# A change to a kernel

A Trainium2 kernel in Tile. Each change is traced through the code before it is run; then its result is given, and at the end why.

## The inputs

The reference program's inputs, by name, type and shape:

~~~text
L0_attn_x: float32 [8, 512, 256]
L0_attn_ln_gamma: float32 [256]
L0_attn_ln_beta: float32 [256]
L0_attn_W_in: float32 [1024, 256]
L0_attn_conv_w: float32 [512, 1, 4]
L0_attn_conv_b: float32 [512]
L0_attn_W_out: float32 [256, 512]
L0_attn_A: float32 [16, 16]
L0_attn_Bm: float32 [16, 512]
L0_attn_Cm: float32 [16, 512]
L0_ffn_w1: float32 [8, 256, 1024]
L0_ffn_b1: float32 [8, 1024]
L0_ffn_w2: float32 [8, 1024, 256]
L0_ffn_b2: float32 [8, 256]
L0_ffn_wr: float32 [256, 8]
L0_ffn_br: float32 [8]
L0_c: float32 [8, 256]
L0_wmod: float32 [256, 1536]
~~~

## The kernel

This version passes the check below. Parts that the changes do not touch are left out, as marked.

~~~python
from contextlib import ExitStack, contextmanager
from itertools import count as count_from
import concourse.bass as bass
import concourse.tile as tile
from concourse import mybir
from concourse.masks import make_identity
from concourse.bass_types import dram_disjoint_views
from concourse._compat import with_exitstack
FP = mybir.dt.float32
I32 = mybir.dt.int32
AF = mybir.ActivationFunctionType
ALU = mybir.AluOpType
AX = mybir.AxisListType
PSUM = bass.MemoryType.PSUM
DRAM = bass.MemoryType.DRAM
P = 128
EPS = 1e-5
BLK = 256
OWN = 260
PAR = {}
_at = 0
for _name, _n in (
# ... lines 23 to 27 left out
NPAR = _at
class Plan:
    QUEUES = {"tensor": "PE", "vector": "DVE", "scalar": "ACT", "gpsimd": "POOL", "sync": "SP"}
    REACH = {"PE": 0.35, "DVE": 0.2, "ACT": 0.25, "POOL": 0.3, "SP": 2.2}
    class Engine:
        def __init__(self, plan, name):
            self.plan, self.name = plan, name
        def __getattr__(self, op):
            if op.isupper():
                return getattr(getattr(self.plan.nc, self.name), op)
            return lambda *a, **k: self.plan.add(self.name, op, a, k)
    def __init__(self, tc, last=None):
        self.tc, self.nc = tc, tc.nc
        self.free = {q: last.free[q] if last else 0.0 for q in self.REACH}
        self.ops, self.touched, self.tiles = [], {}, {}
        self.due, self.also, self.pairing = 0.0, ([], []), 0
        for name in self.QUEUES:
            setattr(self, name, self.Engine(self, name))
    @contextmanager
    def wanting(self, tiles=(), done=()):
        was, self.also = self.also, (list(tiles), list(done))
        yield
        self.also = was
    @contextmanager
    def side_by_side(self):
        self.pairing = len(self.ops) + 1
        yield
        self.pairing = 0
    @staticmethod
    def region(ap):
        t = ap.tensor
        row = 1
        for n in t.shape[1:]:
            row *= n
        if ap.space == DRAM:
            return t, (0, 1), (ap.offset, ap.offset + 1 + sum((n - 1) * s for s, n in ap.ap))
        p, c = divmod(ap.offset, row)
        return t, (p, p + ap.ap[0][1]), (c, c + 1 + sum((n - 1) * s for s, n in ap.ap[1:]))
    @staticmethod
    def length(queue, op, outs, ins):
        size = 1
        for ap in outs + ins:
# ... lines 70 to 82 left out
        if "dma" in op:
            return 1.3 if queue == "POOL" else 0.4
        if queue == "DVE":
            if op == "bn_stats":
                return 0.41
            if op in ("bn_aggr", "max"):
                return 0.17
            return 0.16 if size < 64 else (0.15 if op == "scalar_tensor_tensor" else 0.12) + 0.0011 * size
        if queue == "ACT":
            return 0.2 + 0.0015 * size if op != "copy" else 0.1 + 0.00095 * size
        return 1.2 if size < 64 else 0.1 + 0.0023 * size
    def call(self, name, fn, outs, ins, length):
        me = dict(
            i=len(self.ops), queue=self.QUEUES[name], calls=[fn], due=self.due,
            before=set(), after=set(), uses=set(), length=length,
            size=0, out=None, pairing=0, indirect=False,
        )
        self.ops.append(me)
        for ap in outs:
            n = 4
            for _, c in ap.ap:
                n *= c
            me["size"] += n
        self.enter(me, [(ap, False) for ap in ins] + [(ap, True) for ap in outs])
    def add(self, name, op, args, kw):
        queue = self.QUEUES[name]
        out = kw["out"] if "out" in kw else args[0]
        ins = []
        for v in [*args, *kw.values()]:
            v = getattr(v, "ap", None) if isinstance(v, bass.IndirectOffsetOnAxis) else v
            if isinstance(v, bass.AP) and v is not out:
                ins.append(v)
        if op == "matmul":
            ins = [kw["lhsT"], kw["rhs"]]
        length = self.length(queue, op, [out], ins)
        last = self.ops[-1] if self.ops else None
        small = queue == "PE" and (ins[0].shape[0] < P or ins[0].shape[-1] < P)
        if queue == "PE" and last and last["queue"] == "PE" and (
            last["out"] == out.tensor.name or (self.pairing and last["pairing"] == self.pairing)
        ):
            me = last
            me["calls"].append(lambda: getattr(getattr(self.nc, name), op)(*args, **kw))
            me["length"] += 0.05 if self.pairing else length
        else:
            me = dict(
                i=len(self.ops), queue=queue, due=self.due,
                calls=[lambda: getattr(getattr(self.nc, name), op)(*args, **kw)],
                before=set(), after=set(), uses=set(), length=length + (0.3 if small else 0.0),
                size=0, out=out.tensor.name, pairing=self.pairing,
            )
            self.ops.append(me)
        if op == "activation":
            me["table"] = {AF.Gelu: 1, AF.Silu: 2, AF.Tanh: 2}.get(args[2] if len(args) > 2 else None)
        if "dma" in op:
            me["size"] = 4
            for _, n in out.ap:
                me["size"] *= n
            me["indirect"] = "indirect" in op
        self.enter(me, [(a, False) for a in ins + self.also[1]] + [(out, True)])
    def enter(self, me, accesses):
        for ap, write in accesses:
# ... lines 144 to 155 left out
        for j in me["before"]:
            self.ops[j]["after"].add(me["i"])
    def order(self):
        ops = self.ops
        for o in reversed(ops):
            for j in o["after"]:
                a = ops[j]
                o["due"] = min(o["due"], a["due"] - a["length"] - self.reach(o))
        missing = [len(o["before"]) for o in ops]
        ready = {q: [] for q in self.REACH}
        start = [0.0] * len(ops)
        for o in ops:
            if not o["before"]:
                ready[o["queue"]].append(o)
        free = self.free
        left = {n: len(users) for n, (_, users) in self.tiles.items()}
        slots, turn, held, wire = {}, {}, set(), 0.0
        for n, (t, _) in self.tiles.items():
            slots.setdefault(t.tag, [0.0] * (t.bufs or t.tag_meta.bufs))
            if t._space != PSUM:
                turn.setdefault(t.tag, []).append(n)
        done = [0.0] * len(ops)
        order, table = [], 2
        def may(o):
            at, need = start[o["i"]], {}
            for n in o["uses"] - held:
                need.setdefault(self.tiles[n][0].tag, []).append(n)
            for tag, names in need.items():
                if tag in turn and not set(names) <= set(turn[tag][: len(names)]):
                    return None
                if len(slots[tag]) < len(names):
                    return None
                at = max(at, sorted(slots[tag])[len(names) - 1])
            return at
        while len(order) < len(ops):
            best = None
            for q, l in ready.items():
                for o in l:
                    at = may(o)
                    if at is None:
                        continue
                    at = max(at, free[q])
                    if o.get("table") not in (None, table):
                        at += 1.3
                    if best is None or (at, o["due"]) < best[:2]:
                        best = (at, o["due"], o)
            assert best is not None, "no buffer for any instruction that could be next"
            at, _, o = best
            table = o.get("table") or table
            for n in o["uses"] - held:
                held.add(n)
                if self.tiles[n][0].tag in turn:
                    turn[self.tiles[n][0].tag].remove(n)
                slots[self.tiles[n][0].tag].remove(min(slots[self.tiles[n][0].tag]))
            ready[o["queue"]].remove(o)
            free[o["queue"]] = at + o["length"]
            end = at + o["length"]
            if o["size"]:
                if o["indirect"]:
                    end += 9.0
                else:
                    wire = max(wire, end) + o["size"] / 300e3
                    end = wire
            done[o["i"]] = end
            o["at"] = at
            order.append(o)
            for n in o["uses"]:
                if o["i"] in self.tiles[n][1]:
                    self.tiles[n][1].discard(o["i"])
                    left[n] -= 1
                    o_end = end + self.reach(o)
                    t = self.tiles[n][0]
                    self.ends = getattr(self, "ends", {})
# ... lines 229 to 237 left out
        return sorted(order, key=lambda o: (o["at"], o["i"]))
    def reach(self, o):
        return 2.2 if o["size"] else self.REACH[o["queue"]]
    def emit(self):
        E = mybir.EngineType
        order = self.order()
        with self.tc.manual_schedule(engines={E.PE, E.DVE, E.Activation, E.Pool, E.SP}):
            for o in order:
                for fn in o["calls"]:
                    fn()
# ... lines 248 to 263 left out
):
    nc = tc.nc
    B, L, D = x.shape
    DI = w_outT.shape[0]
    DS = cm.shape[0]
    E, _, FF = w1.shape
    TAPS = 4
    KD = D // P
    KI = DI // P
    KF = FF // P
    NT = L // P
    STEPS = L.bit_length() - 1
    TOK = B * L
    NB = TOK // P
    JB = BLK // P
    FEW, NEARLY = 6, 4
    assert (FEW * NT - E) // 2 + 1 >= NEARLY
    NPAIR, NSING = TOK // BLK - NEARLY, E - 1
    NSLOT = NPAIR + NSING
    assert 1 << STEPS == L and D == 2 * P
    cpool = ctx.enter_context(tc.tile_pool(name="const", bufs=1))
    dpool = ctx.enter_context(tc.tile_pool(name="scratch", bufs=1, space=DRAM))
    ident = cpool.tile([P, P], FP, name="ident")
    make_identity(nc, ident)
    plan = Plan(tc)
    chip, nc = nc, plan
    nc.due = 1e6
    nhalf = cpool.tile([P, NT], FP, name="nhalf")
    nc.gpsimd.memset(nhalf, -0.5)
    prio = cpool.tile([P, E], FP, name="prio")
    for e in range(E):
        nc.gpsimd.memset(prio[:, e : e + 1], float(E - e))
    pt = cpool.tile([P, NPAR], FP, name="pt")
    nc.sync.dma_start(out=pt, in_=par)
    def view(name, pattern=None, **kw):
        lo, hi = PAR[name]
        v = pt[:, lo:hi]
        return v.rearrange(pattern, **kw) if pattern else v
# ... lines 302 to 307 left out
    at = cpool.tile([DS, STEPS, 2, DS], FP, name="at")
    brt = cpool.tile([P, E], FP, name="brt")
    lower = cpool.tile([P, P], FP, name="lower")
# ... lines 311 to 315 left out
    ones = cpool.tile([P, P], FP, name="ones")
    nc.gpsimd.memset(ones, 1.0)
    tok = cpool.tile([P, NB], I32, name="tok")
    nc.gpsimd.iota(tok, pattern=[[P, NB]], base=0, channel_multiplier=1)
    seen = cpool.tile([P, E], FP, name="seen")
# ... lines 321 to 323 left out
    run = cpool.tile([1, E], FP, name="run")
    sl_at = cpool.tile([1, 4, NSLOT], FP, name="sl_at")
# ... lines 326 to 333 left out
    ex_at = cpool.tile([1, 2, 2 * E], FP, name="ex_at")
# ... lines 335 to 337 left out
    NIDS = E * TOK + BLK
    ROW = OWN + 3 * D
    ids_d = dpool.tile([NIDS, 1], I32, name="ids_d")
    id_views = dram_disjoint_views(ids_d, NB)
    xp_d = dpool.tile([TOK + BLK, ROW], FP, name="xp_d")
    fill = cpool.tile([P, NIDS // P], I32, name="fill")
# ... lines 344 to 346 left out
    epool = ctx.enter_context(tc.tile_pool(name="early", bufs=1))
    xg0 = epool.tile([P, JB, ROW], FP, name="xg0", tag="xg0")
    zero = xg0[:, 0, :]
    nc.vector.memset(zero, 0.0)
    ids = epool.tile([P, NEARLY + NSLOT, JB], I32, name="ids")
    taken = epool.tile([1, E], FP, name="taken")
    modT = cpool.tile([P, 6, B], FP, name="modT")
    mod_d = dpool.tile([B, 3 * D], FP, name="mod_d")
    modb_d = dpool.tile([B, 3 * D], FP, name="modb_d")
    CH, SP = 4, 32
    NC = L // CH
    SPAN = (8, 4, 4)
    assert SPAN[0] * SPAN[1] * SPAN[2] == NC
    with tc.tile_pool(name="wa", bufs=1) as wa, tc.tile_pool(
        name="a3", bufs=3
    ) as a3, tc.tile_pool(
        name="a2", bufs=2
    ) as a2, tc.tile_pool(
        name="rowp", bufs=2
    ) as rowp, tc.tile_pool(
        name="sm", bufs=4
    ) as sm, tc.tile_pool(name="ps_t", bufs=2, space=PSUM) as ps_t, tc.tile_pool(
        name="ps_x", bufs=3, space=PSUM
    ) as ps_x, tc.tile_pool(name="ps_s", bufs=1, space=PSUM) as ps_s, tc.tile_pool(
        name="ps_o", bufs=2, space=PSUM
    ) as ps_o:
        def load_x(b):
            xt = a3.tile([P, NT, D], FP, name="xt")
            nc.sync.dma_start(out=xt, in_=x[b].rearrange("(n p) d -> p n d", p=P))
            return xt
        wmh = []
        for half in range(2):
            w = epool.tile([P, KD, 3 * D], FP, name=f"wm{half}", tag="w8", bufs=2)
# ... lines 380 to 386 left out
        wi = wa.tile([P, KD, 2 * DI], FP, name="wi")
# ... lines 388 to 390 left out
        cmt = wa.tile([DS, DI], FP, name="cmt")
        nc.sync.dma_start(out=cmt, in_=cm)
        nc.sync.dma_start(out=brt, in_=br.partition_broadcast(P))
        wo = wa.tile([P, KI, D], FP, name="wo")
# ... lines 395 to 398 left out
        wxo = epool.tile([P, 2, KI * D], FP, name="wxo", tag="gl0")
        ct = wa.tile([P, KD, B], FP, name="ct")
        nc.scalar.activation(ct, cT, AF.Tanh, scale=0.5)
        sT = wa.tile([P, KD, B], FP, name="sT")
        nc.vector.scalar_tensor_tensor(sT, ct, 1.0, cT, ALU.add, ALU.mult)
        nc.vector.tensor_scalar(sT, sT, 0.5, None, ALU.mult)
        def three(dst, lhs, half, rows_):
            w = wmh[half]
            pm = ps_x.tile([rows_, 2 * D], FP, name=f"pm{half}_{rows_}", tag="px")
            pg = ps_x.tile([rows_, D], FP, name=f"pg{half}_{rows_}", tag="px")
# ... lines 409 to 420 left out
            gate = sm.tile([P, D], FP, name="gate", bufs=1)[0:rows_, :]
            nc.vector.tensor_copy(gate, pg)
            mag = sm.tile([P, D], FP, name="mag", bufs=1)[0:rows_, :]
# ... lines 424 to 427 left out
        s0 = wa.tile([P, KD, P], FP, name="s0")
        nc.vector.tensor_copy(s0, sT[:, :, 0:1].to_broadcast([P, KD, P]))
        bc0 = a3.tile([P, 3, D], FP, name="bc0", tag="bc")
        three(bc0, s0, 0, P)
        def vectors():
            for half, to in ((0, mod_d), (1, modb_d)):
                mod = wa.tile([B, 3, D], FP, name=f"mod{half}", tag="mod")
                three(mod, sT, half, B)
                nc.sync.dma_start(out=to, in_=mod.rearrange("b i d -> b (i d)"))
            pf = ps_o.tile([P, 6, B], FP, name="pf", tag="po")
# ... lines 438 to 448 left out
            mT = wa.tile([P, KD, B], FP, name="mT")
# ... lines 450 to 453 left out
            rw = wa.tile([P, KD, 2, B, E], FP, name="rw")
            rg = wa.tile([P, KD, B, E], FP, name="rg")
# ... lines 456 to 466 left out
            psc = ps_s.tile([P, 2, B, E], FP, name="psc", tag="ps")
# ... lines 468 to 473 left out
            rsum = wa.tile([P, 2, B, E], FP, name="rsum")
# ... lines 475 to 480 left out
            for k in range(KD):
                pw2 = ps_t.tile([P, DI], FP, name=f"pw2_{k}", tag="tp")
# ... lines 483 to 487 left out
            pr = ps_s.tile([P, KI, B, E], FP, name="pr", tag="ps")
# ... lines 489 to 496 left out
            wr2 = wa.tile([P, KI, B, E], FP, name="wr2")
            nc.vector.tensor_copy(wr2, pr)
            return rw, rsum, wr2
        def states():
            for j in range(STEPS - 1):
                pa = ps_s.tile([DS, 2, DS], FP, name="pa", tag="ps")
                for s in range(2):
                    nc.tensor.matmul(
                        pa[:, s], lhsT=at[:, j, 1 - s], rhs=at[:, j, s], start=True, stop=True
                    )
                nc.vector.tensor_copy(at[:, j + 1], pa)
            i16 = ident[0:DS, 0:DS]
            a3t = wa.tile([DS, DS], FP, name="a3t")
            pa3 = ps_s.tile([DS, DS], FP, name="pa3", tag="ps")
            nc.tensor.matmul(pa3, lhsT=at[:, 0, 1], rhs=at[:, 1, 0], start=True, stop=True)
            nc.vector.tensor_copy(a3t, pa3)
            power = [i16, at[:, 0, 0], at[:, 1, 0], a3t, at[:, 2, 0]]
            lt = wa.tile([DS, CH, P], FP, name="lt")
            nc.vector.memset(lt, 0.0)
            for i in range(CH):
                for j in range(i + 1):
                    nc.vector.tensor_copy(lt[:, i, j * SP : j * SP + DS], power[i - j])
                nc.vector.tensor_copy(lt[:, i, DS : 2 * DS], power[i + 1])
            cs = wa.tile([P, CH, DI], FP, name="cs")
            for i in range(CH):
                pq = ps_x.tile([P, DI], FP, name=f"pq_{i}", tag="px")
                nc.tensor.matmul(pq, lhsT=lt[:, i, :], rhs=cmt, start=True, stop=True)
                nc.scalar.copy(cs[:, i, :], pq)
            more = wa.tile([DS, 6, DS], FP, name="more")
            pmo = ps_s.tile([DS, 5, DS], FP, name="pmo", tag="ps")
            for i, (l, r) in enumerate((
                (at[:, 3, 0], at[:, 2, 1]), (at[:, 4, 0], at[:, 2, 1]), (at[:, 4, 0], at[:, 3, 1]),
                (at[:, 6, 1], at[:, 5, 0]), (at[:, 8, 1], at[:, 7, 0]),
            )):
                nc.tensor.matmul(pmo[:, i], lhsT=l, rhs=r, start=True, stop=True)
            nc.vector.tensor_copy(more[:, 0:5], pmo)
            pm28 = ps_s.tile([DS, DS], FP, name="pm28", tag="ps")
            nc.tensor.matmul(pm28, lhsT=at[:, 4, 0], rhs=more[:, 0], start=True, stop=True)
            nc.vector.tensor_copy(more[:, 5], pm28)
            back = [i16, at[:, 2, 1], at[:, 3, 1], more[:, 0], at[:, 4, 1], more[:, 1], more[:, 2],
                    more[:, 5]]
            pw1 = ps_s.tile([P, SPAN[0], DS], FP, name="pw1", tag="ps")
            for g in range(SPAN[0]):
                nc.tensor.matmul(pw1[:, g], lhsT=lt[:, CH - 1, :], rhs=back[g], start=True, stop=True)
            wb = wa.tile([P, SPAN[0], 2 * DS], FP, name="wb")
            nc.vector.memset(wb, 0.0)
            nc.vector.tensor_copy(wb[:, :, DS:], pw1)
            gaps = [at[:, 5, 0], at[:, 6, 0], more[:, 3], at[:, 7, 0], at[:, 8, 0], more[:, 4]]
            lx = wa.tile([DS, len(gaps), 2 * DS], FP, name="lx")
            nc.vector.memset(lx, 0.0)
            for j, m in enumerate(gaps):
                nc.vector.tensor_copy(lx[:, j, DS:], m)
            ix = wa.tile([DS, 2 * DS], FP, name="ix")
            nc.vector.memset(ix, 0.0)
            nc.vector.tensor_copy(ix[:, DS:], i16)
            pm2 = ps_s.tile([2 * DS, len(gaps), 2 * DS], FP, name="pm2", tag="ps")
            for j in range(len(gaps)):
                nc.tensor.matmul(pm2[:, j], lhsT=lx[:, j, :], rhs=ix, start=True, stop=True)
            lm = wa.tile([2 * DS, len(gaps), 2 * DS], FP, name="lm")
            nc.vector.tensor_copy(lm, pm2)
            wx = wxo[:, 1].rearrange("p (j d) -> p j d", j=KI)
            for g in range(KI // 2):
                pw = ps_t.tile([P, 2, D], FP, name="pw", tag="tp")
                for i in range(2):
                    for k in range(KD):
                        nc.tensor.transpose(
                            pw[:, i, k * P : (k + 1) * P],
                            wi[:, k, (2 * g + i) * P : (2 * g + i + 1) * P], ident,
                        )
                nc.scalar.copy(wx[:, 2 * g : 2 * g + 2, :], pw)
            bw = wa.tile([P, KD, SP], FP, name="bw")
            nc.vector.memset(bw, 0.0)
            pb = ps_s.tile([P, KD, DS], FP, name="pb", tag="ps")
            for k in range(KD):
                for j in range(KI):
                    nc.tensor.matmul(
                        pb[:, k], lhsT=wx[:, j, k * P : (k + 1) * P], rhs=bmT[:, j, :],
                        start=(j == 0), stop=(j == KI - 1),
                    )
            nc.vector.tensor_copy(bw[:, :, 0:DS], pb)
            return cs, wb, lm, bw
        def stats(src, b, which, rs=None, nm=None):
            mv = sm.tile([P, NT, 2], FP, name=f"mv{which}_{b}", tag=f"mv{which}", bufs=2)
            for n in range(NT):
                st = sm.tile([P, nc.vector.BN_STATS_DIM], FP, name=f"st{which}_{b}_{n}", tag=f"st{which}")
                nc.vector.bn_stats(st, src[:, n, :])
                nc.vector.bn_aggr(mv[:, n, :], st)
            ve = sm.tile([P, NT], FP, name=f"ve{which}_{b}", tag=f"ve{which}", bufs=2)
            nc.vector.tensor_scalar(ve, mv[:, :, 1], EPS, None, ALU.add)
            if rs is None:
                rs = sm.tile([P, NT], FP, name=f"rs{which}_{b}", tag=f"rs{which}", bufs=2)
                nm = sm.tile([P, NT], FP, name=f"nm{which}_{b}", tag=f"nm{which}", bufs=2)
            nc.gpsimd.tensor_tensor(rs, ve, nhalf, ALU.pow)
            nc.vector.scalar_tensor_tensor(nm, mv[:, :, 0], -1.0, rs, ALU.mult, ALU.mult)
            return rs, nm
        def normed(dst, src, rs, nm):
            for n in range(NT):
                nc.scalar.activation(
                    dst[:, n, :], src[:, n, :], AF.Identity,
                    bias=nm[:, n : n + 1], scale=rs[:, n : n + 1],
                )
        def rows(v):
            return v.unsqueeze(1).to_broadcast([P, NT, D])
        def rows_(v):
            return v.unsqueeze(1).to_broadcast([P, NT, E])
        def to_features(dst, src, scale, shift, name):
            for k in range(KD):
                tp = ps_t.tile([P, L], FP, name=f"tp_{name}_{k}", tag="tp")
# ... lines 605 to 615 left out
        def project(xnT, b, chunk):
            px = ps_x.tile([P, L], FP, name=f"px_{b}_{chunk}", tag="px")
            for k in range(KD):
                nc.tensor.matmul(
                    px, lhsT=wi[:, k, chunk * P : (chunk + 1) * P], rhs=xnT[:, k, :],
                    start=(k == 0), stop=(k == KD - 1),
                )
            return px
        def stage_norm(b):
            xt = xts.pop(b)
            if b == 0:
                bc = bc0
            else:
                bc = a3.tile([P, 3, D], FP, name="bc")
                nc.sync.dma_start(
                    out=bc, in_=mod_d[b].rearrange("(i d) -> i d", d=D).partition_broadcast(P)
                )
            if b + 2 < B:
                xts[b + 2] = load_x(b + 2)
            xn = a2.tile([P, NT, D], FP, name="xn")
            normed(xn, xt, *stats(xt, b, 0))
            h = a3.tile([P, NT, D], FP, name="h")
            nc.vector.tensor_tensor(h, xn, rows(bc[:, 1, :]), ALU.mult)
            nc.vector.tensor_tensor(h, h, rows(bc[:, 0, :]), ALU.add)
            normed(xn, h, *stats(h, b, 1))
            xnT = a3.tile([P, KD, L], FP, name="xnT")
            to_features(
                xnT, xn, lambda k: gamma[:, k : k + 1], lambda k: beta[:, k : k + 1], f"a{b}"
            )
            return dict(b=b, xt=xt, bc=bc, h=h, xnT=xnT)
        def stage_base(t):
            b, xt, bc, h = (t[k] for k in ("b", "xt", "bc", "h"))
            base = h
            nc.gpsimd.tensor_tensor(base, base, rows(bc[:, 2, :]), ALU.mult)
            nc.gpsimd.tensor_tensor(base, base, xt, ALU.add)
            wb_ = a2.tile([P, KI, D + E], FP, name="wb_")
            nc.gpsimd.tensor_tensor(
                wb_[:, :, 0:D], wo, bc[:, 2, :].unsqueeze(1).to_broadcast([P, KI, D]), ALU.mult
            )
            nc.gpsimd.tensor_copy(wb_[:, :, D:], wr2[:, :, b, :])
            baseT = a2.tile([P, KD, L], FP, name="baseT")
            to_features(baseT, base, None, None, f"b{b}")
            t.update(base=base, wb_=wb_, baseT=baseT)
        def stage_conv(t):
            b, xnT = t["b"], t["xnT"]
            pv = ps_s.tile([P, NC], FP, name=f"pv_{b}", tag="ps")
            v = a3.tile([P, NC], FP, name="v")
            with nc.wanting([v]):
                for i in range(CH):
                    for k in range(KD):
                        nc.tensor.matmul(
                            pv[i * SP : (i + 1) * SP, :], lhsT=bw[:, k, :],
                            rhs=xnT[:, k, :].rearrange("p (c i) -> p i c", i=CH)[:, i, :],
                            start=(k == 0), stop=(k == KD - 1),
                        )
            nc.vector.tensor_copy(v, pv)
            ca = v[0:SP, :]
            lo, at_lm = 1, 0
            for step, span in enumerate(SPAN):
                pd = ps_s.tile([SP, NC], FP, name=f"pd_{b}_{step}", tag="ps")
                far = range(1, 1 + span) if step == 0 else range(lo, lo * span, lo)
                for i, gap in enumerate(far):
                    nc.tensor.matmul(
                        pd[:, gap:], lhsT=wb[:, i, :] if step == 0 else lm[:, at_lm, :],
                        rhs=(v if step == 0 else ca)[:, : NC - gap],
                        start=(i == 0), stop=(i == len(far) - 1),
                    )
                    at_lm += step > 0
                gap = far[0]
                nc.vector.tensor_tensor(ca[:, gap:], ca[:, gap:], pd[:, gap:], ALU.add)
                lo *= span
            sv = a2.tile([P, KI, L], FP, name="sv")
            for j in range(KI):
                u = a2.tile([P, TAPS - 1 + L], FP, name="u", bufs=4)
                nc.gpsimd.memset(u[:, 0 : TAPS - 1], 0.0)
                cv = sv[:, j, :]
                with nc.wanting([u, sv]):
                    px = project(xnT, b, j)
                nc.scalar.copy(u[:, TAPS - 1 :], px)
                nc.scalar.activation(
                    cv, px, AF.Identity, bias=cb_[:, j : j + 1], scale=cw[:, j, TAPS - 1 : TAPS]
                )
                for tap in range(TAPS - 2, -1, -1):
                    nc.vector.scalar_tensor_tensor(
                        cv, u[:, tap : tap + L], cw[:, j, tap : tap + 1], cv,
                        ALU.mult, ALU.add,
                    )
                nc.scalar.activation(cv, cv, AF.Silu)
            t.update(v=v, sv=sv)
        def stage_out(t):
# ... lines 706 to 709 left out
            for j in range(KI):
                tz = a3.tile([P, L], FP, name=f"tz_{b}_{j}", tag="tz")
# ... lines 712 to 714 left out
                pc = ps_x.tile([P, L], FP, name=f"pc_{b}_{j}", tag="px")
# ... lines 716 to 725 left out
            xr = rowp.tile([P, NT, OWN], FP, name="xr")
            x1 = xr[:, :, 0:D]
            lg = sm.tile([P, NT, E], FP, name="lg")
            for n in range(NT):
                po = ps_o.tile([P, D + E], FP, name="po", tag="po")
# ... lines 731 to 747 left out
            add = sm.tile([P, NT, E], FP, name="add")
# ... lines 749 to 753 left out
            top = sm.tile([P, NT, 8], FP, name="top")
            for n in range(NT):
                nc.vector.max(top[:, n, :], lg[:, n, :])
            eq = sm.tile([P, NT, E], FP, name="eq")
# ... lines 758 to 763 left out
            first = sm.tile([P, NT, 1], FP, name="first")
            nc.vector.tensor_reduce(first, eq, AX.X, ALU.max)
            oh = sm.tile([P, NT, E], FP, name="oh")
            nc.vector.tensor_tensor(oh, eq, first.to_broadcast([P, NT, E]), ALU.is_equal)
            t.update(xr=xr, top=top, oh=oh)
        def stage_place(t):
            b, xr, top, oh = (t[k] for k in ("b", "xr", "top", "oh"))
            gt = sm.tile([P, NT, 1], FP, name="gt")
            nc.vector.tensor_tensor(gt, top[:, :, 0:1], top[:, :, 1:2], ALU.subtract)
            nc.scalar.activation(gt, gt, AF.Tanh, scale=0.5)
            nc.vector.tensor_scalar(
                xr[:, :, D + 2], gt[:, :, 0], 0.5, 0.5, ALU.mult, ALU.add
            )
            nc.vector.memset(xr[:, :, D + 3 : OWN], 0.0)
            nc.sync.dma_start(
                out=xp_d[b * L : (b + 1) * L, 0:OWN].rearrange("(n p) c -> p n c", p=P), in_=xr
            )
            for n in range(b + 1 if b else 0, min(b + 2, B)):
                nc.sync.dma_start(
                    out=xp_d[n * L : (n + 1) * L, OWN:ROW], in_=modb_d[n].partition_broadcast(L)
                )
            sx = sm.tile([P, NT, E], FP, name="sx")
            nc.vector.tensor_copy(sx[:, 0, :], seen)
            for n in range(1, NT):
                nc.vector.tensor_tensor(sx[:, n, :], sx[:, n - 1, :], oh[:, n - 1, :], ALU.add)
            nc.vector.tensor_tensor(seen, sx[:, NT - 1, :], oh[:, NT - 1, :], ALU.add)
            pk = ps_t.tile([P, NT, E], FP, name="pk", tag="tp")
            for i, (m, r) in enumerate(((lower, oh), (ones, sx))):
                nc.tensor.matmul(
                    pk.rearrange("p n e -> p (n e)"), lhsT=m,
                    rhs=r.rearrange("p n e -> p (n e)"), start=(i == 0), stop=(i == 1),
                )
            at_ = sm.tile([P, NT, E], FP, name="at_")
            nc.vector.tensor_tensor(at_, pk, oh, ALU.mult)
            rowf = sm.tile([P, NT, 1], FP, name="rowf")
            nc.vector.tensor_reduce(rowf, at_, AX.X, ALU.add)
            row = sm.tile([P, NT], I32, name="row")
            nc.vector.tensor_copy(row, rowf[:, :, 0])
            for n in range(NT):
                with plan.wanting(done=[ids_d]):
                    nc.gpsimd.indirect_dma_start(
                        out=id_views[b * NT + n],
                        out_offset=bass.IndirectOffsetOnAxis(ap=row[:, n : n + 1], axis=0),
                        in_=tok[:, b * NT + n : b * NT + n + 1], in_offset=None,
                        bounds_check=E * TOK - 1, oob_is_err=False,
                    )
        def count(extra, shift, name):
            prun = ps_t.tile([1, E], FP, name=f"prun{name}", tag="tp")
            nc.tensor.matmul(prun, lhsT=ones[:, 0:1], rhs=seen, start=True, stop=True)
            cf = epool.tile([1, E], FP, name=f"cf{name}")
            nc.vector.tensor_tensor(cf, prun, ex_at[:, 1, 0:E], ALU.subtract)
            nc.vector.scalar_tensor_tensor(cf, taken, -float(BLK), cf, ALU.mult, ALU.add)
            if extra:
                nc.vector.tensor_scalar(cf, cf, float(extra), None, ALU.add)
            ci = epool.tile([1, E], I32, name=f"ci{name}")
            nc.vector.tensor_copy(ci, cf)
            nc.vector.tensor_single_scalar(ci, ci, shift, op=ALU.logical_shift_right)
            return ci
        def early_table():
            n = NEARLY
            nc.gpsimd.memset(taken, 0.0)
            num = epool.tile([1, E], FP, name="num_e")
            nc.vector.tensor_copy(num, count(0, BLK.bit_length() - 1, "_e"))
            cum = sums(epool, num, E, "_e")
            prev = epool.tile([1, E], FP, name="prev_e")
            nc.vector.tensor_tensor(prev, cum, num, ALU.subtract)
            first = epool.tile([1, E], FP, name="first_e")
# ... lines 831 to 833 left out
            done = epool.tile([1, n, 1 + E], FP, name="done_e")
# ... lines 835 to 839 left out
            mine = epool.tile([1, 2, n, E], FP, name="mine_e")
# ... lines 841 to 848 left out
            ef = epool.tile([1, 2, n, 1], FP, name="ef_e")
# ... lines 850 to 853 left out
            ei = epool.tile([1, 2, n], I32, name="ei_e")
# ... lines 855 to 859 left out
        def sums(pool, v, n, name):
            gap = 1
            while gap < n:
                w = pool.tile([1, n], FP, name=f"cum{name}_{gap}")
                nc.vector.tensor_copy(w[:, 0:gap], v[:, 0:gap])
                nc.vector.tensor_tensor(w[:, gap:], v[:, gap:], v[:, : n - gap], ALU.add)
                v, gap = w, 2 * gap
            return v
        outf = dram_disjoint_views(out.rearrange("b l d -> (b l) d"), (NEARLY + NSLOT) * JB)
        where = {}
        def tiles(i):
            return JB if i < NEARLY + NPAIR else 1
        def loads(fn, outs, ins, length):
            if nc is plan:
                plan.call("sync", fn, outs, ins, length)
            else:
                fn()
        def name_tokens(i, behind=()):
            jb, at_ = tiles(i), where[i][1]
            def fn():
                o = chip.sync.value_load(at_, min_val=0, max_val=E * TOK)
                chip.sync.dma_start(
                    out=ids[:, i, 0:jb],
                    in_=ids_d[bass.ds(o, jb * P), :].rearrange("(p j) o -> p (j o)", j=jb),
                )
            loads(fn, [ids[:, i, 0:jb]], [at_, *id_views[: FEW * NT], *behind], 0.8)
        def expert_of(i, w1t, w2t, b1t, b2t, behind=()):
            number = where[i][0]
            def fn():
                e = chip.sync.value_load(number, min_val=0, max_val=E - 1)
                chip.sync.dma_start(
                    out=w1t, in_=w1[bass.ds(e, 1)].rearrange("o (k p) f -> p (o k) f", p=P)
                )
                chip.sync.dma_start(out=b1t, in_=par[:, bass.ds(e * KF, KF)])
                chip.sync.dma_start(
                    out=b2t, in_=b2[bass.ds(e, 1)].rearrange("o d -> (o d)").partition_broadcast(P)
                )
                chip.sync.dma_start(
                    out=w2t, in_=w2[bass.ds(e, 1)].rearrange("o (k p) d -> p (o k) d", p=P)
                )
            loads(fn, [w1t, b1t, b2t, w2t], [number, *behind], 2.5)
            return i, w1t, b1t, b2t, w2t
        def rows_of(i, xg, upto):
            for j in range(tiles(i)):
                nc.gpsimd.indirect_dma_start(
                    out=xg[:, j, :], out_offset=None, in_=xp_d[0:upto, :],
                    in_offset=bass.IndirectOffsetOnAxis(ap=ids[:, i, j : j + 1], axis=0),
                    bounds_check=upto - 1, oob_is_err=False,
                )
            return xg
# ... lines 910 to 925 left out
        def layer1(t, hT, gl, ph_tile):
            i, w1t, b1t, b2t, w2t, xg = t
            n = tiles(i) * P
            for f in range(KF):
                ph = ph_tile()
                for k in range(KD):
                    nc.tensor.matmul(
                        ph[:, 0:n], lhsT=w1t[:, k, f * P : (f + 1) * P], rhs=hT[:, k, 0:n],
                        start=(k == 0), stop=(k == KD - 1),
                    )
                nc.scalar.activation(gl[:, f, 0:n], ph[:, 0:n], AF.Gelu, bias=b1t[:, f : f + 1])
            return gl
        PERIOD = 36.0
        cs, wb, lm, bw = states()
        rw, rsum, wr2 = vectors()
        for b in range(B):
            nc.due = (b + 3) * PERIOD
            t = stage_norm(b)
            stage_base(t)
            stage_conv(t)
            stage_out(t)
            stage_place(t)
            if b == FEW - 1:
                nc.due = (B + 3) * PERIOD
                ei = early_table()
                for i in range(NEARLY):
# ... lines 952 to 954 left out
                for i in range(2):
                    if i == 0:
                        weights = [
                            epool.tile(shape, FP, name=f"w{n}_0", tag="w8", bufs=2)
                            for n, shape in ((1, [P, KD, FF]), (2, [P, KF, D]))
                        ]
                    pre.append(rows_of(
                        i, epool.tile([P, JB, ROW], FP, name=f"xg_{i}", tag=f"xg{i}"), (b + 1) * L
                    ))
                    hTs.append(features(
                        i, pre[i], epool.tile([P, JB, D], FP, name=f"hg_{i}", tag="hg"),
                        epool.tile([P, KD, BLK], FP, name=f"hT_{i}"),
                        ps_t.tile([P, KD, BLK], FP, name=f"tp_{i}", tag="tp"),
                    ))
                slot0 = (*expert_of(
                    0, *weights, epool.tile([P, KF], FP, name="b1_0"),
                    epool.tile([P, D], FP, name="b2_0"), pre,
                ), pre[0])
        cnt = count(P - 1, P.bit_length() - 1, "_l")
        nc.due = (B + 4) * PERIOD
        gl0 = layer1(
            slot0, hTs[0], epool.tile([P, KF, BLK], FP, name="gl_0", tag="gl0"),
            lambda: ps_x.tile([P, BLK], FP, name="ph_0", tag="px"),
        )
        plan.emit()
    with tc.tile_pool(name="g", bufs=2) as gp, tc.tile_pool(
        name="wts", bufs=4
    ) as wts, tc.tile_pool(name="tab", bufs=1) as tab, tc.tile_pool(
        name="blk", bufs=6
    ) as blk, tc.tile_pool(name="blk2", bufs=2) as blk2, tc.tile_pool(name="ps_r", bufs=2, space=PSUM) as ps_r, tc.tile_pool(
        name="ps_h", bufs=4, space=PSUM
    ) as ps_h, tc.tile_pool(name="ps_y", bufs=2, space=PSUM) as ps_y:
        plan = nc = Plan(tc, plan)
        SLOT, behind = 14.5, plan.free["PE"]
        nc.due = behind + 4 * SLOT
        turn = count_from()
        def fetched(i, xg=None, behind=()):
            t = expert_of(
                i, wts.tile([P, KD, FF], FP, name="w1t"), wts.tile([P, KF, D], FP, name="w2t"),
                blk.tile([P, KF], FP, name="b1t"), blk.tile([P, D], FP, name="b2t"), behind,
            )
            if xg is None:
                at = next(turn) % 5
                pool, n = (blk, 3) if at < 3 else (blk2, 2)
                xg = rows_of(
                    i, pool.tile([P, JB, ROW], FP, name="xg", tag=f"xg_{n}", bufs=n),
# ... lines 1001 to 1004 left out
        half = tab.tile([1, 2 * E], I32, name="half")
        nc.vector.tensor_single_scalar(half[:, 0:E], cnt, 1, op=ALU.logical_shift_right)
        nc.vector.tensor_single_scalar(half[:, E:], cnt, 1, op=ALU.bitwise_and)
        num = tab.tile([1, 2 * E], FP, name="num")
        nc.vector.tensor_copy(num, half)
        cum = sums(tab, num, 2 * E, "_l")
        base = tab.tile([1, 2 * E], FP, name="base")
# ... lines 1012 to 1021 left out
        lim = tab.tile([1, NSLOT], FP, name="lim")
# ... lines 1023 to 1027 left out
        use = tab.tile([1, NSLOT], FP, name="use")
        nc.vector.tensor_tensor(use, sl_at[:, 0, :], lim, ALU.is_lt)
        unit = tab.tile([1, NSLOT], FP, name="unit")
# ... lines 1031 to 1033 left out
        dif = tab.tile([1, NSLOT], FP, name="dif")
# ... lines 1035 to 1037 left out
        done = tab.tile([1, NSLOT, 1 + 2 * E], FP, name="done")
# ... lines 1039 to 1043 left out
        mine = tab.tile([1, 2, NSLOT, 2 * E], FP, name="mine")
# ... lines 1045 to 1054 left out
        ef = tab.tile([1, 2, NSLOT, 1], FP, name="ef")
# ... lines 1056 to 1065 left out
        ei = tab.tile([1, 2, NSLOT], I32, name="ei")
# ... lines 1067 to 1069 left out
        empty = tab.tile([1, 1, 1], FP, name="empty")
# ... lines 1071 to 1073 left out
        filled = tab.tile([1, 1], I32, name="filled")
        nc.vector.tensor_scalar(filled, empty[:, :, 0], -1.0, float(NSING), ALU.mult, ALU.add)
        FIRST = E // 2
        EACH = NPAIR // FIRST
        order = list(range(NPAIR - EACH * FIRST))
# ... lines 1079 to 1084 left out
        def layer2(t, gl):
            i, w1t, b1t, b2t, w2t, xg = t
            mg = xg[:, :, OWN:ROW]
            ot = gp.tile([P, JB, D], FP, name="ot")
            for j in range(tiles(i)):
                py = ps_y.tile([P, D], FP, name="py")
# ... lines 1091 to 1106 left out
        def made(t):
            return features(
                t[0], t[-1], gp.tile([P, JB, D], FP, name="hg"),
                gp.tile([P, KD, BLK], FP, name="hT"), ps_r.tile([P, KD, BLK], FP, name="tp"),
            )
        def work(slots, got, begun=None):
            ahead, pending = len(got), None
            hT = None if begun else made(got[0])
            for n in range(len(slots)):
# ... lines 1116 to 1128 left out
                else:
                    gl = layer1(
                        got[n], hT, gp.tile([P, KF, BLK], FP, name="gl"),
                        lambda: ps_h.tile([P, BLK], FP, name="ph"),
# ... lines 1133 to 1143 left out
        more = nc.values_load(filled[0:1, 0:1], min_val=0, max_val=NSING)
        for at, part in ((FIRST, rest[:1]), (FIRST + 1, rest[1:])):
# ... lines 1146 to 1149 left out
def _chunks(a):
    import numpy as np
    a = a.reshape(-1, P, *a.shape[1:])
    return np.moveaxis(a, 1, 0).reshape(P, -1)
def kernel(**inputs):
# ... lines 1155 to 1185 left out
    args = [
        nc.dram_tensor(k, t.shape, mybir.dt.from_np(t.dtype), kind="ExternalInput").ap()
        for k, t in arrays.items()
    ]
    args.append(
        nc.dram_tensor("out_0", v["L0_attn_x"].shape, FP, kind="ExternalOutput").ap()
# ... lines 1192 to 1197 left out
~~~

## The check

Each version is built for the chip and then run in the instruction-level simulator with its race detector on. The run must end, and the outputs must be finite and agree with the reference within bounds. A version can fail by a data race, a semaphore race, a deadlock, NaN or inf, wrong values, a read of memory that it has not written, or a refusal by the build. The simulator fills memory that was never written with NaN and refuses most reads of bytes that still belong to an earlier tile. Tile gives a tile its slot at its first write; tiles of one tag take their slots in the order in which the code first writes them, while other ready work may be reordered; a deadlock over slots is found when the kernel is built. The race detector takes semaphore waits and drains, with what follows from them, as order. Queue order serves between TensorE's matmuls and transposes, except in the row-tile case below; on another engine it does not order a compute instruction's write after an earlier compute instruction's read, whatever the distance. It also counts as data races, when nothing orders them, two engines on one PSUM bank and 32-partition quadrant, reads included; two matmuls from different row tiles of one tiling mode into one bank and quadrant; and two Pool instructions in which different Q7 cores both read or both write the same 16 partitions, the cores being counted from each operand's start partition. A wait on an engine's compute instruction covers its earlier compute instructions. Most reads of SBUF or PSUM bytes last written under another tensor's name are refused, padding included.

## Change 1, to the kernel above

~~~diff
--- before.py
+++ after.py
@@ -41,6 +41,7 @@
         self.free = {q: last.free[q] if last else 0.0 for q in self.REACH}
         self.ops, self.touched, self.tiles = [], {}, {}
         self.due, self.also, self.pairing = 0.0, ([], []), 0
+        self.earliest, self.hold, self.warm = 0.0, 0.0, None
         for name in self.QUEUES:
             setattr(self, name, self.Engine(self, name))
     @contextmanager
@@ -93,7 +94,7 @@
         return 1.2 if size < 64 else 0.1 + 0.0023 * size
     def call(self, name, fn, outs, ins, length):
         me = dict(
-            i=len(self.ops), queue=self.QUEUES[name], calls=[fn], due=self.due,
+            i=len(self.ops), queue=self.QUEUES[name], calls=[fn], due=self.due, earliest=self.earliest,
             before=set(), after=set(), uses=set(), length=length,
             size=0, out=None, pairing=0, indirect=False,
         )
@@ -125,7 +126,7 @@
             me["length"] += 0.05 if self.pairing else length
         else:
             me = dict(
-                i=len(self.ops), queue=queue, due=self.due,
+                i=len(self.ops), queue=queue, due=self.due, earliest=self.earliest,
                 calls=[lambda: getattr(getattr(self.nc, name), op)(*args, **kw)],
                 before=set(), after=set(), uses=set(), length=length + (0.3 if small else 0.0),
                 size=0, out=out.tensor.name, pairing=self.pairing,
@@ -163,7 +164,7 @@
                 o["due"] = min(o["due"], a["due"] - a["length"] - self.reach(o))
         missing = [len(o["before"]) for o in ops]
         ready = {q: [] for q in self.REACH}
-        start = [0.0] * len(ops)
+        start = [o["earliest"] for o in ops]
         for o in ops:
             if not o["before"]:
                 ready[o["queue"]].append(o)
@@ -175,7 +176,7 @@
             if t._space != PSUM:
                 turn.setdefault(t.tag, []).append(n)
         done = [0.0] * len(ops)
-        order, table = [], 2
+        order, table, fillers = [], 2, 0
         def may(o):
             at, need = start[o["i"]], {}
             for n in o["uses"] - held:
@@ -187,9 +188,10 @@
                     return None
                 at = max(at, sorted(slots[tag])[len(names) - 1])
             return at
-        while len(order) < len(ops):
+        while len(order) < len(ops) + fillers:
             best = None
             for q, l in ready.items():
+                could = []
                 for o in l:
                     at = may(o)
                     if at is None:
@@ -197,10 +199,15 @@
                     at = max(at, free[q])
                     if o.get("table") not in (None, table):
                         at += 1.3
-                    if best is None or (at, o["due"]) < best[:2]:
-                        best = (at, o["due"], o)
+                    could.append((at, o["due"], o["i"], o))
+                if could:
+                    mine = min(could)
+                    if mine[0] < self.hold:
+                        mine = min((c for c in could if c[0] < mine[0] + 0.3), key=lambda c: c[1:3])
+                    if best is None or mine[:3] < best[:3]:
+                        best = mine
             assert best is not None, "no buffer for any instruction that could be next"
-            at, _, o = best
+            at, _, _, o = best
             table = o.get("table") or table
             for n in o["uses"] - held:
                 held.add(n)
@@ -208,8 +215,16 @@
                     turn[self.tiles[n][0].tag].remove(n)
                 slots[self.tiles[n][0].tag].remove(min(slots[self.tiles[n][0].tag]))
             ready[o["queue"]].remove(o)
-            free[o["queue"]] = at + o["length"]
-            end = at + o["length"]
+            length = o["length"]
+            if self.warm and o["queue"] == "PE" and at < self.warm[0]:
+                slow = 2 if at < self.warm[1] else 1
+                n = int(0.8 * (at - free["PE"]) / (slow * self.warm[2]))
+                if n > 0:
+                    order.append(dict(i=-1, at=free["PE"], queue="PE", calls=[self.warm[3]] * n))
+                    fillers += 1
+                length *= slow
+            free[o["queue"]] = at + length
+            end = at + length
             if o["size"]:
                 if o["indirect"]:
                     end += 9.0
@@ -504,19 +519,19 @@
                     nc.tensor.matmul(
                         pa[:, s], lhsT=at[:, j, 1 - s], rhs=at[:, j, s], start=True, stop=True
                     )
-                nc.vector.tensor_copy(at[:, j + 1], pa)
+                nc.scalar.copy(at[:, j + 1], pa)
             i16 = ident[0:DS, 0:DS]
             a3t = wa.tile([DS, DS], FP, name="a3t")
             pa3 = ps_s.tile([DS, DS], FP, name="pa3", tag="ps")
             nc.tensor.matmul(pa3, lhsT=at[:, 0, 1], rhs=at[:, 1, 0], start=True, stop=True)
-            nc.vector.tensor_copy(a3t, pa3)
+            nc.scalar.copy(a3t, pa3)
             power = [i16, at[:, 0, 0], at[:, 1, 0], a3t, at[:, 2, 0]]
             lt = wa.tile([DS, CH, P], FP, name="lt")
             nc.vector.memset(lt, 0.0)
             for i in range(CH):
                 for j in range(i + 1):
-                    nc.vector.tensor_copy(lt[:, i, j * SP : j * SP + DS], power[i - j])
-                nc.vector.tensor_copy(lt[:, i, DS : 2 * DS], power[i + 1])
+                    nc.scalar.copy(lt[:, i, j * SP : j * SP + DS], power[i - j])
+                nc.scalar.copy(lt[:, i, DS : 2 * DS], power[i + 1])
             cs = wa.tile([P, CH, DI], FP, name="cs")
             for i in range(CH):
                 pq = ps_x.tile([P, DI], FP, name=f"pq_{i}", tag="px")
@@ -529,10 +544,10 @@
                 (at[:, 6, 1], at[:, 5, 0]), (at[:, 8, 1], at[:, 7, 0]),
             )):
                 nc.tensor.matmul(pmo[:, i], lhsT=l, rhs=r, start=True, stop=True)
-            nc.vector.tensor_copy(more[:, 0:5], pmo)
+            nc.scalar.copy(more[:, 0:5], pmo)
             pm28 = ps_s.tile([DS, DS], FP, name="pm28", tag="ps")
             nc.tensor.matmul(pm28, lhsT=at[:, 4, 0], rhs=more[:, 0], start=True, stop=True)
-            nc.vector.tensor_copy(more[:, 5], pm28)
+            nc.scalar.copy(more[:, 5], pm28)
             back = [i16, at[:, 2, 1], at[:, 3, 1], more[:, 0], at[:, 4, 1], more[:, 1], more[:, 2],
                     more[:, 5]]
             pw1 = ps_s.tile([P, SPAN[0], DS], FP, name="pw1", tag="ps")
@@ -540,20 +555,20 @@
                 nc.tensor.matmul(pw1[:, g], lhsT=lt[:, CH - 1, :], rhs=back[g], start=True, stop=True)
             wb = wa.tile([P, SPAN[0], 2 * DS], FP, name="wb")
             nc.vector.memset(wb, 0.0)
-            nc.vector.tensor_copy(wb[:, :, DS:], pw1)
+            nc.scalar.copy(wb[:, :, DS:], pw1)
             gaps = [at[:, 5, 0], at[:, 6, 0], more[:, 3], at[:, 7, 0], at[:, 8, 0], more[:, 4]]
             lx = wa.tile([DS, len(gaps), 2 * DS], FP, name="lx")
             nc.vector.memset(lx, 0.0)
             for j, m in enumerate(gaps):
-                nc.vector.tensor_copy(lx[:, j, DS:], m)
+                nc.scalar.copy(lx[:, j, DS:], m)
             ix = wa.tile([DS, 2 * DS], FP, name="ix")
             nc.vector.memset(ix, 0.0)
-            nc.vector.tensor_copy(ix[:, DS:], i16)
+            nc.scalar.copy(ix[:, DS:], i16)
             pm2 = ps_s.tile([2 * DS, len(gaps), 2 * DS], FP, name="pm2", tag="ps")
             for j in range(len(gaps)):
                 nc.tensor.matmul(pm2[:, j], lhsT=lx[:, j, :], rhs=ix, start=True, stop=True)
             lm = wa.tile([2 * DS, len(gaps), 2 * DS], FP, name="lm")
-            nc.vector.tensor_copy(lm, pm2)
+            nc.scalar.copy(lm, pm2)
             wx = wxo[:, 1].rearrange("p (j d) -> p j d", j=KI)
             for g in range(KI // 2):
                 pw = ps_t.tile([P, 2, D], FP, name="pw", tag="tp")
@@ -573,7 +588,7 @@
                         pb[:, k], lhsT=wx[:, j, k * P : (k + 1) * P], rhs=bmT[:, j, :],
                         start=(j == 0), stop=(j == KI - 1),
                     )
-            nc.vector.tensor_copy(bw[:, :, 0:DS], pb)
+            nc.scalar.copy(bw[:, :, 0:DS], pb)
             return cs, wb, lm, bw
         def stats(src, b, which, rs=None, nm=None):
             mv = sm.tile([P, NT, 2], FP, name=f"mv{which}_{b}", tag=f"mv{which}", bufs=2)
@@ -936,12 +951,22 @@
                 nc.scalar.activation(gl[:, f, 0:n], ph[:, 0:n], AF.Gelu, bias=b1t[:, f : f + 1])
             return gl
         PERIOD = 36.0
+        pwarm = ps_o.tile([P, 2, P], FP, name="pwarm", tag="po")
+        ones2 = ones.unsqueeze(1).to_broadcast([P, 2, P])
+        plan.hold = 24.0
+        plan.warm = (20.0, 7.8, 0.47, lambda: chip.tensor.matmul(
+            pwarm, lhsT=ident, rhs=ones2, start=True, stop=True
+        ))
         cs, wb, lm, bw = states()
+        nc.earliest = 20.0
         rw, rsum, wr2 = vectors()
         for b in range(B):
-            nc.due = (b + 3) * PERIOD
+            nc.due = (b + 3) * PERIOD if b else 20.0
+            nc.earliest = 0.0 if b == 0 else 14.0
             t = stage_norm(b)
+            nc.due, nc.earliest = (b + 3) * PERIOD, 24.0
             stage_base(t)
+            nc.earliest = 0.0
             stage_conv(t)
             stage_out(t)
             stage_place(t)
~~~

### Trace

1. The diff, in order.
 - `Plan.__init__` gains `earliest`, `hold` and `warm`. No buffer is touched.
 - `call` and `add` store `earliest` in each op. A merged PE op keeps its first value.
 - `order()` seeds `start` from `earliest`, counts `fillers`, and picks per queue by due time while `mine[0] < self.hold`.
 - `order()` also inserts dicts with `i=-1` on PE that carry `self.warm[3]` n times, and doubles PE lengths before 7.8.
 - `states()` moves copies from VectorE to ScalarE: `at`, `a3t`, `lt`, `more`, `wb`, `lx`, `ix`, `lm`, `bw`. PSUM tag "ps" is read by these.
 - Before `states()`: new PSUM tile `pwarm` [128, 2, 128] in `ps_o` tag "po", a view `ones2` of `ones`, `hold` = 24.0, and `warm` with a lambda issuing a matmul directly on `chip`.
 - `nc.due` and `nc.earliest` are set around `vectors()` and the stages.

2. Do the new fields break the bookkeeping? A filler has no "length" or "size", and it is appended to `order` only. The final `sorted(order, key=lambda o: (o["at"], o["i"]))` needs "at" and "i", and both are present. `emit` needs "calls", also present. Two fillers with equal keys do not compare dicts. The tuples in `could` carry a unique `o["i"]` before the dict. The loop bound `len(ops) + fillers` matches one append per filler. The second `Plan(tc, plan)` has `warm` None and `hold` 0.0, so it keeps the old behaviour. The omitted lines 229 to 237 are taken as unchanged by the diff.

3. Can the due-first pick break a dependence? Candidates come from `ready`, and `may(o)` still checks `turn` and slots. A later candidate within 0.3 of the queue's earliest may be taken, which only idles the queue slightly. Dependent ops enter `ready` through `missing`, whose handling is partly left out and unchanged. Closed.

4. Are the ScalarE copies legal? `nc.scalar.copy(at[:, j + 1], pa)` reads fp32 PSUM and writes SBUF, which ScalarE may do. Source and destination have the same partition counts: DS for `a3t` and `more`, 2*DS for `lm`, P for `wb` and `bw`. `add` takes `args[0]` as the output and the other APs as inputs, so `enter` receives the same regions as before with a different queue. The zeroing of `lt` stays on VectorE, so memset to copy becomes a cross-engine write after write. Both are issued as tile accesses, and Tile generates the semaphores. The copies stay fp32, so values do not change.

5. Does `pwarm` fit? Banks are ps_t 2, ps_x 3, ps_s 1, ps_o 2, in all 8. The tile is 2*128*4 = 1024 bytes, inside one 2048-byte bank and sharing an existing slot of "po". The output is 256 columns, and each matmul is a closed group with `start=True, stop=True`. The moving operand has a zero-step middle dimension, 2 x 128 elements per partition. Operands are fp32 in SBUF, output fp32 in PSUM. Legal.

6. Could the unmodelled "po" slot deadlock? The plan thinks both slots are free, yet `pwarm` holds one until its last filler. Fillers are added only when the following PE op has `at < 20.0`, and their own time is the earlier `free["PE"]`. `pf` belongs to `vectors()`, recorded with `earliest` 20.0. The first `po` of `stage_out` needs `wb_` or `base`, made by `stage_base` at `earliest` 24.0, on what its name and the `t.update` suggest; its matmul lines are left out. So fillers precede the tag's other tiles in emission, and `pwarm` can be released afterwards. No cycle appears.

7. Who writes the fillers' operands before the first filler? The stationary operand is `ident`. `make_identity(nc, ident)` stands before `chip, nc = nc, plan`, so it is issued directly, ahead of everything planned. Closed for `ident`.

8. The moving operand is `ones2`, a view of `ones`. Its only printed writer is `nc.gpsimd.memset(ones, 1.0)`, after `chip, nc = nc, plan`. There `nc` is the plan, so this memset is recorded by `add` and issued only in `emit`. The filler lambda is not recorded by `add`: no entry in `before` ties it to the memset.

9. When is the first filler emitted? `self.free` starts at 0.0 for every queue. The first PE op of the plan uses loaded data: `states()` reads `at`, and the transposes read `wi`. A DMA from SP has length 0.4 and `reach` 2.2, so a consumer starts at 2.6 or later. With at = 2.6, `slow` is 2 and n = int(0.8 * 2.6 / (2 * 0.47)) = int(2.21) = 2. A later start gives more: at 5.0, n = int(4.25) = 4; at 10.0, `slow` is 1 and n = 17. Only a start of 20 or later would suppress it, or one below 1.175. Small early loads feed this chain, and the warm interval of 20 with the 7.8 switch is aimed at just this gap.

10. The filler is appended as `dict(i=-1, at=free["PE"], ...)`, hence at = 0.0, i = -1. The memset of `ones` has at >= 0.0 and i >= 0. Whatever time the Pool queue gives it, even 0.0, the key (0.0, -1) sorts first. So `emit` calls `chip.tensor.matmul(pwarm, lhsT=ident, rhs=ones2, ...)` before any planned op, including the memset.

11. Could Tile restore the order? Inside `manual_schedule` PE and Pool are listed, and dependences come from accesses in the order issued. The matmul is seen as a read of a tile with no earlier writer; the later memset becomes a write after that read. The tile has no slot yet either, since a slot comes at first write. Either way the read meets bytes nobody wrote under the name `ones`. That `pwarm` is never read does not help, because the offence is in the operand read.

12. Later fillers, such as one between two `states()` matmuls, may come after the memset and be sound. The first one decides. The omitted lines around `ones` (311 to 315, 321 to 323) precede or follow its printed tile call and cannot place an unplanned write before it except after line 317, which no printed line suggests.

13. Weighing: the ScalarE moves, the PSUM slot and the due-first choice close. The one fault is certain on any schedule with an early PE gap: a filler at time 0.0 reads `ones` ahead of its planned memset. Forecast: refusal for a read of unwritten memory, ahead of a NaN finding or a general build rule as less likely labels.

Verdict before the run: it reads memory that it has not written, or goes out of bounds (chance of passing: 10 in 100).

### Result

The version read memory that it had not written, or went out of bounds.

~~~text
RuntimeError: Attempt to read data for sbuf tensor ones_71 (id: 13) accessed memory that's uninitialized
~~~

## Trying a fix

Steps 8 to 11 found this: `ones_71` is the tile `ones`, read uninitialized through `ones2` by a filler emitted before the planned memset. This repair writes `ones` before `plan.emit()`, as `ident` already is, for every filler. Issuing its memset through `chip` does so.

~~~diff
--- before.py
+++ after.py
@@ -330,5 +330,5 @@
     )
     ones = cpool.tile([P, P], FP, name="ones")
-    nc.gpsimd.memset(ones, 1.0)
+    chip.gpsimd.memset(ones, 1.0)
     tok = cpool.tile([P, NB], I32, name="tok")
     nc.gpsimd.iota(tok, pattern=[[P, NB]], base=0, channel_multiplier=1)
~~~

The memset now precedes every emitted instruction in issue order, so Tile makes the first filler wait for Pool's write. Planned readers of `ones` have no planned writer left, just like readers of `ident`. The remaining risk is a fault hidden so far: `pwarm` holds a slot of tag "po" that the plan does not count, and its release to `pf` or `po` rests on all fillers coming earlier. The printed `earliest` values make that likely, so a pass is expected. Chance of passing: 84 in 100.

The patched version passed the check.

The run confirms that `ones` is written before the first filler and that `pwarm` raises no slot fault; it does not show when `pwarm` is released (not run on a chip). The patch cures the fault and keeps the change whole. It gives up the planner's account of one Pool `memset`: the filler really waits for it, while `order()` no longer counts its time.

## Why change 1 failed

The rule is that all memory a matmul such as this filler reads must already have been written by an earlier instruction. It comes from the check's text, which fails a read of memory that the version has not written. Tile makes a read wait only for writes already issued. Before the change, the matmuls in the printed code that read `ones` went through `add`, whose records placed the planned memset ahead of them.

On a chip (not run) the stray values would reach only `pwarm`, which no printed line reads. By the Trainium skill's page on PSUM, a matmul with `first_mm` overwrites its outputs, whatever was left there. The outputs would likely be unharmed, so only the checker objects.

The trace in hindsight. The forecast was right. Steps 8 to 10 decided it, and they hold. The counts in step 9 hold on recount: int(2.21) = 2, int(4.25) = 4, int(17.02) = 17, with the threshold at 1.175. One remark in step 1 is too wide: the copies into `lt`, `lx` and `ix` read SBUF tiles, not PSUM tag "ps"; nothing rested on it. Step 2 is too wide in saying that the second plan keeps the old behaviour: with `warm` None and `hold` 0.0, candidates equal in `at` and `due` are now picked by `o["i"]`, where the old loop kept the first one it met. The failure does not turn on it. Step 9 rested on a guess about when the first PE op starts, since part of the `order` and `length` code and the loads feeding `at` are left out; step 6 rested partly on left-out lines of `stage_out`, and step 12 on unseen lines near `ones`. The result settles that `ones` was read before any write. The patched version's pass supports steps 3 to 6 on legality, slots and the moved copies, in the build and the simulator only; it tests them together and none alone.

To carry over. When a hand-written scheduler gains instructions that bypass its dependence records, check for each operand they read that the kernel itself must write that its writer is issued before the earliest place where such an instruction can be sorted.
